# A change to a kernel

A Trainium2 kernel in raw Bass. Each change is traced through the code before it is run; then its result is given, and at the end why.

## The inputs

The reference program's inputs, by name, type and shape:

~~~text
x: float32 [16, 128, 256]
ctx_1024: float32 [16, 128, 256]
L0_attn_Wk: float32 [256, 256]
L0_attn_Wv: float32 [256, 256]
L0_attn_Wo: float32 [256, 256]
L0_attn_freqs: float32 [256]
L0_ffn_router_w: float32 [8, 256]
L0_ffn_up_proj: float32 [8, 256, 512]
L0_ffn_down_proj: float32 [8, 256, 256]
~~~

## The kernel

This version passes the check below. Parts that the changes do not touch are left out, as marked.

~~~python
from contextlib import ExitStack
import numpy as np
import concourse.bass as bass
from concourse import mybir
ALU = mybir.AluOpType
ACT = mybir.ActivationFunctionType
AX_X = mybir.AxisListType.X
F32 = mybir.dt.float32
F32R = mybir.dt.float32r
F16 = mybir.dt.float16
I32 = mybir.dt.int32
P = 128
B, T, D = 16, 128, 256
KC = D // P
PAIRS = B // 2
E, DH = 8, 256
TOPK = 2
# ... lines 18 to 20 left out
GAMMA = 0.96875
# ... lines 22 to 28 left out
SIN_MAX = 3.1415925
DVE_ROWS, POOL_ROWS, ACT_ROWS = range(0, 13), range(13, 20), range(20, TOPK * B)
C_DECAY, C_TRI, C_IDENT, C_ONE, C_ROW = 0, P, 2 * P, 3 * P, 3 * P + 1
C_PREF = C_ROW + P
C_CODE = C_PREF + E
C_END = C_CODE + TOPK * B
H_STRICT, H_ONES, H_ROW, H_CODE = 0, P, 2 * P, 3 * P
# ... lines 36 to 43 stand in the diff
BY_DVE = 6
HALF = 63.5
def shape_constants():
    i = np.arange(P)
    decay = np.where(i[:, None] >= i[None, :], GAMMA ** (i[None, :] - i[:, None]).astype(np.float64), 0.0)
    decay = decay / np.sqrt(decay.sum(1))[None, :] / np.sqrt(D)
    c = np.zeros((P, C_END), np.float32)
    c[:, C_DECAY:C_DECAY + P] = decay.T
    c[:, C_TRI:C_TRI + P] = i[:, None] <= i[None, :]
    c[:, C_IDENT:C_IDENT + P] = np.eye(P)
    c[:, C_ONE] = 1.0
    c[:, C_ROW:C_ROW + P] = i[None, :]
    c[:, C_PREF:C_PREF + E] = E - np.arange(E)[None, :]
# ... lines 57 to 65 left out
def decoder_block(nc, x, xT, ctxt, ctxT, wvT, woT, freq, routerT, weights, consts, halves, out):
    with ExitStack() as scope:
        def sb(name, shape, dt=F32):
            return scope.enter_context(nc.sbuf_tensor(name, shape, dt))
        def ps(name, shape, dt=F32):
            return scope.enter_context(nc.psum_tensor(name, shape, dt))
        def sem(name):
            return scope.enter_context(nc.semaphore(name))
        const = sb("const", [P, C_END])
        wv = sb("wv", [P, KC, D])
        wo = sb("wo", [P, KC, D])
        wr = sb("wr", [P, KC, E])
# ... lines 78 to 82 left out
        rotor = sb("rotor", [P, 2, 2, D])
# ... lines 84 to 86 left out
        w_in = [keep[:, s * W_END:(s + 1) * W_END] for s in range(2)]
        x_in = [keep[:, 2 * W_END + s * 2 * D:2 * W_END + (s + 1) * 2 * D].rearrange("p (q d) -> p q d", q=2)
                for s in range(2)]
        space = sb("space", [P, PAIRS * TOPK * 2 * D])
# ... lines 91 to 97 left out
        c_in = [work[:, 1, s, :].rearrange("p (q d) -> p q d", q=2) for s in range(2)]
        cT_in = [work[:, 2, s, :].rearrange("p (q k t) -> p q k t", q=2, k=KC) for s in range(2)]
        turned = work[:, 3, :, :].rearrange("p q (h d) -> p q h d", h=2)
        back = sb("back", [P, 2, 2, D])
        got = part_of_space(2 * KC * T).rearrange("p (q k t) -> p q k t", q=2, k=KC)
        st1 = sb("st1", [P, 2, 6])
        mv1 = sb("mv1", [P, 2, 2])
        sd1 = sb("sd1", [P, 2])
        rs1 = sb("rs1", [P, 2])
        x1 = [sb(f"x1_{s}", [P, 2, D]) for s in range(2)]
        x1T = sb("x1T", [P, 2, KC, T])
        att = sb("att", [P, 2, T])
        vabs = sb("vabs", [P, 2])
        vmax = sb("vmax", [P, 2])
        vinv = sb("vinv", [P, 2])
        cs = sb("cs", [P, 2, D])
        st2 = sb("st2", [P, 2, 6])
        mv2 = sb("mv2", [P, 2, 2])
        sd2 = sb("sd2", [P, 2])
        rs2 = sb("rs2", [P, 2])
        x2 = [sb(f"x2_{s}", [P, 2, D]) for s in range(2)]
        x2T = sb("x2T", [P, 2, KC, T])
        logits = sb("logits", [P, B, E])
        eps = sb("eps", [P, 1])
        unused = sb("unused", [P, 1])
        w_hi = sb("w_hi", [P, E, W_END], F32R)
        w_lo = sb("w_lo", [P, E, W_END], F32R)
        parts = sb("parts", [P, 4 * RING, KC, P], F32R)
        xT_hi, xT_lo = parts[:, 0:2, :, :], parts[:, 2:4, :, :]
        wv_hi, wv_lo = (parts[:, n:n + 2, :, :].rearrange("p a b c -> p (a b c)").rearrange("p (k d) -> p k d", k=KC)
                        for n in (4, 6))
        st3 = sb("st3", [P, PAIRS, 2, 6])
        mv3 = sb("mv3", [P, PAIRS, 2, 2])
# ... lines 131 to 136 stand in the diff
        seen = [logits, masked]
        shifted = sb("shifted", [P, TOPK, B])
        expd = sb("expd", [P, TOPK, B])
        top = sb("top", [P, TOPK, B])
        ties = sb("ties", [P, B, E])
        key = sb("key", [P, B, E])
        kmax = sb("kmax", [P, B])
        pick = sb("pick", [P, TOPK, B, E])
        chosen = sb("chosen", [P, B + 1, E], F16)
# ... lines 146 to 176 left out
        xs_hi, xs_lo, hid_hi, hid_lo = ([parts[:, RING * n + s, :, :] for s in range(RING)] for n in range(4))
        silu, hid = cs[:, 0, :], cs[:, 1, :]
        x2_dram = nc.dram_tensor("x2_dram", (N, ROW), F32, kind="Internal").ap()
        y_dram = nc.dram_tensor("y_dram", (TOPK * N, D), F32, kind="Internal").ap()
        x2_pairs = x2_dram.rearrange("(j t q) d -> j t q d", q=2, t=T)[:, :, :, 0:D]
        gate_rows = x2_dram.rearrange("(j t q) d -> t j q d", q=2, t=T)[:, :, :, D:ROW]
        y_pairs = y_dram.rearrange("(j t n) d -> j t (n d)", t=T, n=2 * TOPK)
        p_v = ps("p_v", [P, 2, D])
        p_c = ps("p_c", [P, 2, 2, D])
        p_y = ps("p_y", [P, 2, D])
        p_t = ps("p_t", [P, 2, KC, T])
        p_s = ps("p_s", [P, 2 * D])
# ... lines 189 to 200 stand in the diff
        p_ht = p_t[:, 0, :, :]
        p_down = [p_s[:, 0:D], p_a[:, 0, :], p_r[:, 0:D]]
        rs3_again = p_a[:, 1, 0:2 * PAIRS].rearrange("p (j q) -> p j q", q=2)
        tri = const[:, C_TRI:C_TRI + P]
        ident = const[:, C_IDENT:C_IDENT + P]
        decay = const[:, C_DECAY:C_DECAY + P].rearrange("p (a s) -> p a s", a=1).to_broadcast([P, 2, T])
        const_in, half_in, wv_in, proj_in, freq_in = (sem(n) for n in (
            "const_in", "half_in", "wv_in", "proj_in", "freq_in"))
        carried = sem("carried")
        w_ok = [sem(f"w_ok{s}") for s in range(2)]
        hi_ok, lo_ok = sem("hi_ok"), sem("lo_ok")
        gate_ok, row_no_ok, row_hot2_ok = sem("gate_ok"), sem("row_no_ok"), sem("row_hot2_ok")
        off_ok, row_hot3_ok = sem("off_ok"), sem("row_hot3_ok")
        route, shift_ok, exp_ok, chosen_ok, place_ok = (sem(n) for n in (
            "route", "shift_ok", "exp_ok", "chosen_ok", "place_ok"))
        row_hot_ok, tile_hot_ok, inv_ok, index_ok, x2_saved = (sem(n) for n in (
            "row_hot_ok", "tile_hot_ok", "inv_ok", "index_ok", "x2_saved"))
        xs_ok = [sem(f"xs_ok{s}") for s in range(HELD)]
        xt_ok, xhi_ok, xlo_ok, up_ok, silu_ok, hid_ok = (sem(n) for n in (
# ... lines 220 to 228 left out
        out_ok = sem("out_ok")
        x_ok = [sem(f"x_ok{s}") for s in range(2)]
        xT_ok = [sem(f"xT_ok{s}") for s in range(2)]
        c_ok = [sem(f"c_ok{s}") for s in range(2)]
        cT_ok = [sem(f"cT_ok{s}") for s in range(2)]
        zeros_ok, router_in = sem("zeros_ok"), sem("router_in")
        wvhi_ok, wvlo_ok, xThi_ok, xTlo_ok = (sem(n) for n in ("wvhi_ok", "wvlo_ok", "xThi_ok", "xTlo_ok"))
        angle_ok, sine_ok, cosine_ok, rotor_ok = (sem(n) for n in ("angle_ok", "sine_ok", "cosine_ok", "rotor_ok"))
        eps_ok = sem("eps_ok")
        clear_ok = sem("clear_ok")
        v_ok, turned_ok, sums_ok, back_ok, got_ok, y_ok = (sem(n) for n in (
            "v_ok", "turned_ok", "sums_ok", "back_ok", "got_ok", "y_ok"))
        r1_ok, st1_ok, mv1_ok, sd1_ok, rs1_ok, x1_ok = (sem(n) for n in (
            "r1_ok", "st1_ok", "mv1_ok", "sd1_ok", "rs1_ok", "x1_ok"))
        t1_ok, x1T_ok, sc_ok, att_ok, sum_ok, vabs_ok, vmax_ok, vinv_ok, cs_ok, av_ok = (sem(n) for n in (
            "t1_ok", "x1T_ok", "sc_ok", "att_ok", "sum_ok", "vabs_ok", "vmax_ok", "vinv_ok", "cs_ok", "av_ok"))
        r2_ok, st2_ok, mv2_ok, sd2_ok, rs2_ok, x2_ok = (sem(n) for n in (
# ... lines 246 to 251 stand in the diff
                step(i, i % 2, lambda k: 0 <= i + k < PAIRS)
            for i in range(first, 2):
                fixed(i)
# ... lines 255 to 262 stand in the diff
            for k in range(-1, TILES + 2):
                fixed(k)
        block = scope.enter_context(nc.Block())
        @block.sync
        def _(sp):
            def flat(v):
                names = "abcd"[:len(v.shape) - 1]
                return v.rearrange(f"p {' '.join(names)} -> p ({' '.join(names)})")
            def load(tile, src, ok, j, s):
                sp.dma_start(flat(tile[s]), src[bass.ds(j, 1), :, :].rearrange("a p n -> p (a n)")).then_inc(ok[s], 16)
            def step(i, s, has):
                if has(2):
                    if isinstance(i, int) and i == 0:
                        sp.wait_ge(v_ok, 1)
                    elif has(0):
                        sp.wait_ge(xTlo_ok, i)
# ... lines 279 to 286 left out
                if has(-2):
                    sp.wait_ge(x2_ok, i - 1)
                    sp.dma_start(x2_pairs[bass.ds(i - 2, 1), :, :, :].rearrange("a t q d -> t (a q) d"),
                                 x2[s][:]).then_inc(x2_out[s], 16)
                if has(1):
                    if has(-1):
                        sp.wait_ge(sc_ok, i)
                    load(cT_in, ctxT, cT_ok, i + 1, 1 - s)
                    if has(-1):
                        sp.wait_ge(cs_ok, i)
                    load(c_in, ctxt, c_ok, i + 1, 1 - s)
                if has(-2):
                    sp.wait_ge(x2_out[s], 8 * (i - s))
                    sp.sem_inc(x2_free, 1)
            sp.sem_inc(x2_free, 2)
            sp.dma_start(freqs[:], freq).then_inc(freq_in, 16)
            load(xT_in, xT, xT_ok, 0, 0)
            sp.dma_start(const[:], consts).then_inc(const_in, 16)
            sp.dma_start(wo[:], woT).then_inc(proj_in, 16)
            step(-1, 1, lambda k: k in (1, 2))
# ... lines 307 to 312 stand in the diff
                sp.dma_start(gate_rows[:, :, q, :], gate_pair[:].rearrange("p (j q) c -> p j q c", q=2)[:, :, q, :]).then_inc(
                    gates_saved, 16)
            for s in range(HELD):
                sp.wait_ge(put_ok[s], 16 * len(range(s, TILES, HELD)))
            for j in range(PAIRS):
                sp.dma_start(y_all[:, j, :, :, :].rearrange("p q c d -> p (q c d)"), y_pairs[j]).then_inc(y_back[j], 16)
            for j in range(PAIRS):
                if j < BY_DVE:
                    sp.wait_ge(res_ok, 2 * j + 2)
                    sp.dma_start(out[j], res[:, j, :, :].rearrange("p q d -> p (q d)")).then_inc(out_ok, 16)
                else:
                    sp.wait_ge(res_ok, BY_DVE + j + 1)
                    sp.dma_start(out[j][:, 0:D], res[:, j, 0, :]).then_inc(out_ok, 16)
                    sp.wait_ge(res2_ok, j - BY_DVE + 1)
                    sp.dma_start(out[j][:, D:], res[:, j, 1, :]).then_inc(out_ok, 16)
            sp.wait_ge(out_ok, 16 * (2 * PAIRS - BY_DVE))
        @block.tensor
        def _(pe):
            def keep_busy(matmuls, data, bank):
# ... lines 332 to 338 stand in the diff
                for n, (xT_part, wv_part) in enumerate(terms):
                    for k in range(KC):
                        last = nc.tensor.matmul(p_v[:, q, :], xT_part[:, q, k, :], wv_part[:, k, :],
                                                start=(n == k == 0), stop=(n == len(terms) - 1 and k == KC - 1))
                return last
# ... lines 344 to 355 stand in the diff
                        for h in range(2):
                            for k in range(KC):
                                last = nc.tensor.matmul(p_c[:, q, h, k * T:(k + 1) * T],
                                                        turned[:, q, h, k * P:(k + 1) * P], tri,
# ... lines 360 to 366 stand in the diff
                            last = nc.tensor.transpose(p_t[:, q, k, :], x1[1 - s][:, q, k * P:(k + 1) * P], ident)
                    last.then_inc(t1_ok, 1)
                if has(1):
                    first = not has(0)
                    if first:
                        pe.wait_ge(xT_ok[0], 16)
                    else:
                        pe.wait_ge(xTlo_ok, i + 1)
# ... lines 375 to 381 stand in the diff
                        pe.wait_ge(att_ok, i - 1)
                    for q in range(2):
                        for k in range(KC):
                            last = nc.tensor.matmul(scores[:, q, :], cT_in[1 - s][:, q, k, :], x1T[:, q, k, :],
                                                    start=(k == 0), stop=(k == KC - 1))
                    last.then_inc(sc_ok, 1)
# ... lines 388 to 394 stand in the diff
                                                start=True, stop=True)
                    last.then_inc(sum_ok, 1)
                if has(0):
                    pe.wait_ge(got_ok, i + 1)
                    for q in range(2):
                        for k in range(KC):
                            last = nc.tensor.matmul(p_y[:, q, :], got[:, q, k, :], wo[:, k, :],
# ... lines 402 to 409 stand in the diff
                    for q in range(2):
                        for k in range(KC):
# ... lines 412 to 418 stand in the diff
                    for q in range(2):
# ... lines 420 to 426 stand in the diff
                    for q in range(2):
                        for k in range(KC):
                            last = nc.tensor.matmul(plog[:, q, :], x2T[:, q, k, :], wr[:, k, :],
# ... lines 430 to 436 stand in the diff
            def above(b, new):
# ... lines 438 to 456 stand in the diff
                nc.tensor.matmul(p_inv, row_hot[:, n, :], tile_hot[:, n - ACT_ROWS[0], :],
                                 start=(n == ACT_ROWS[0]), stop=False)
            for n in DVE_ROWS:
                pe.wait_ge(row_hot_ok, n - DVE_ROWS[0] + 1)
                nc.tensor.matmul(p_inv, row_hot[:, n, :], tile_is[:, n, :], start=False, stop=False)
            for n in POOL_ROWS:
                pe.wait_ge(row_hot2_ok, n - POOL_ROWS[0] + 1)
# ... lines 464 to 470 stand in the diff
                for lhs, w in ((lhs_hi, w_hi), (lhs_hi, w_lo), (lhs_lo, w_hi)):
                    for k in range(KC):
                        last = nc.tensor.matmul(dst, lhs[:, k, :],
                                                w[:].rearrange("p e n -> p (e n)")[:, bass.ds(start + col + k * width, width)],
                                                start=(n == 0), stop=(n == 3 * KC - 1))
                        n += 1
                return last
            count = [0]
            def weights_at(k, name):
# ... lines 480 to 482 left out
                return pe.snap(register, donate=True, min_val=0, max_val=(E - 1) * W_END)
            def tile(k, at, has):
# ... lines 485 to 488 left out
                if has(1):
# ... lines 490 to 493 left out
                    for c in range(KC):
                        last = nc.tensor.transpose(p_xt[:, c, :], xs[s][:, c * P:(c + 1) * P], ident)
# ... lines 496 to 517 left out
        def _(dve):
# ... lines 519 to 552 left out
            def statistics(j, src, st, mv, r_ok, st_ok, mv_ok):
# ... lines 554 to 558 left out
                for q in range(2):
                    nc.vector.bn_aggr(mv[:, q, :], st[:, q, :]).then_inc(mv_ok, 1)
            def normalise(j, src, mv, sd, rs, dst, sd_ok, rs_ok, dst_ok):
                dve.wait_ge(sd_ok, j + 1)
                nc.vector.reciprocal(rs[:], sd[:]).then_inc(rs_ok, 1)
                dve.wait_ge(rs_ok, j + 1)
                for q in range(2):
                    last = nc.vector.tensor_scalar(dst[:, q, :], src[:, q, :], mv[:, q, 0:1], rs[:, q:q + 1],
                                                   ALU.subtract, ALU.mult)
                last.then_inc(dst_ok, 1)
            def turn(j):
                dve.wait_ge(v_ok, j + 1)
                for q in range(2):
                    last = nc.vector.tensor_tensor(
                        turned[:, q, :, :], p_v[:, q:q + 1, :].to_broadcast([P, 2, D]), rotor[:, 0, :, :], ALU.mult)
                last.then_inc(turned_ok, 1)
            links = [0]
            def link(ins):
# ... lines 577 to 597 stand in the diff
                    dve.wait_ge(av_ok, i - 1)
                    nc.vector.tensor_tensor(r2[:], p_a[:], x1[s][:], ALU.add).then_inc(r2_ok, 1)
                if has(-1):
                    normalise(i - 1, r1, mv1, sd1, rs1, x1[1 - s], sd1_ok, rs1_ok, x1_ok)
                if has(0):
                    dve.wait_ge(sums_ok, i + 1)
                    if isinstance(i, int) and i == 0:
                        dve.wait_ge(rotor_ok, 4)
                    if has(-1):
                        dve.wait_ge(got_ok, i)
                    for q in range(2):
                        last = nc.vector.tensor_tensor(back[:, q, :, :], p_c[:, q, :, :], rotor[:, 1, :, :], ALU.mult)
# ... lines 610 to 617 stand in the diff
                if has(-2):
                    dve.wait_ge(x2_free, i - 1)
                    normalise(i - 2, r2, mv2, sd2, rs2, x2[s], sd2_ok, rs2_ok, x2_ok)
                if has(-1):
                    dve.wait_ge(vabs_ok, i)
# ... lines 623 to 630 stand in the diff
                    turn(i + 1)
                    if isinstance(i, int) and i == -1:
                        arguments(1)
                if has(0):
                    dve.wait_ge(y_ok, i + 1)
                    dve.wait_ge(x_ok[s], 8 * (i - s) + 16)
# ... lines 637 to 642 stand in the diff
            nc.vector.tensor_tensor(shifted[:], top[:], top[:, 0:1, :].to_broadcast([P, TOPK, B]), ALU.subtract).then_inc(shift_ok, 1)
            dve.wait_ge(place_ok, 1)
            def both(a, b):
                links[0] += 2
                a.then_inc(route, 1)
                b.then_inc(route, 1)
                dve.wait_ge(route, links[0])
            both(nc.vector.tensor_tensor(placed[:], pick[:], p_place[:, 0:B, :].unsqueeze(1).to_broadcast([P, TOPK, B, E]),
                                         ALU.mult),
                 nc.vector.tensor_scalar(need[:], p_place[:, B, :], HALF, 1.0 / P, ALU.add, ALU.mult))
            both(nc.vector.tensor_reduce(rank[:], placed[:].rearrange("p c b e -> p (c b) e"), AX_X, ALU.add),
                 nc.vector.tensor_scalar(upto[0][:, E:], need[:], ROUND, -ROUND, ALU.add, ALU.add))
            def running(n):
                by = 2 ** n
                return nc.vector.tensor_tensor(upto[n + 1][:, E:], upto[n][:, E:], upto[n][:, E - by:2 * E - by], ALU.add)
            both(nc.vector.tensor_scalar(part[:], rank[:], -HALF, 1.0 / P, ALU.add, ALU.mult), running(0))
            both(nc.vector.tensor_scalar(tile_in[:], part[:], ROUND, -ROUND, ALU.add, ALU.add), running(1))
            nc.vector.scalar_tensor_tensor(row_no[:], tile_in[:], -float(P), rank[:], ALU.mult, ALU.add).then_inc(row_no_ok, 1)
# ... lines 661 to 741 left out
        def _(act):
# ... lines 743 to 755 left out
            def step(i, s, has):
                if has(-1):
# ... lines 758 to 760 left out
                    nc.scalar.activation(x1T[:], p_t[:], ACT.Copy).then_inc(x1T_ok, 1)
                if has(-2):
                    act.wait_ge(mv2_ok, 2 * i - 2)
                    nc.scalar.activation(sd2[:], mv2[:, :, 1], ACT.Sqrt, bias=eps[:]).then_inc(sd2_ok, 1)
                if has(-1):
                    act.wait_ge(sum_ok, i)
                    nc.scalar.activation(vabs[:], rowsum, ACT.Abs).then_inc(vabs_ok, 1)
                if has(2) and has(0):
                    act.wait_ge(xT_ok[s], 8 * (i - s) + 32)
                    act.wait_ge(v_ok, i + 2)
                    nc.scalar.activation(xT_hi, xT_in[s], ACT.Copy).then_inc(xThi_ok, 1)
                if has(0):
                    act.wait_ge(w_ok[s], 8 * (i - s) + 16)
                    nc.scalar.activation(w_hi[:, bass.ds(i, 1), :].rearrange("p a n -> p (a n)"), w_in[s],
                                         ACT.Copy).then_inc(hi_ok, 1)
                if has(-2):
                    act.wait_ge(t2_ok, i - 1)
                    nc.scalar.activation(x2T[:], p_t[:], ACT.Copy).then_inc(x2T_ok, 1)
# ... lines 779 to 784 stand in the diff
            act.wait_ge(row_no_ok, 2)
            for n in ACT_ROWS:
                nc.scalar.activation(off[:, n - ACT_ROWS[0], :], half[:, H_ROW:H_ROW + P], ACT.Abs,
                                     bias=row_neg[:, n:n + 1]).then_inc(off_ok, 1)
            act.wait_ge(off_ok, len(ACT_ROWS))
            nc.scalar.activation(row_hot[:, ACT_ROWS[0]:, :], off, ACT.Relu, bias=const[:, C_ONE:C_ONE + 1],
                                 scale=-1.0).then_inc(row_hot3_ok, 1)
            nc.scalar.activation(unused[:], eps[:], ACT.Silu)
            def tile(k, at, has):
                if has(1):
                    s, _ = at(1)
                    act.wait_ge(xt_ok, k + 2)
                    nc.scalar.activation(xs_hi[s], p_xt, ACT.Copy).then_inc(xhi_ok, 1)
# ... lines 798 to 800 left out
                    nc.scalar.activation(gate_at[:, k + 1:k + 2], first_pick[:, k + 1:k + 2], ACT.Identity,
                                         scale=gates[:, 1:2], bias=gates[:, 0:1]).then_inc(gate_at_ok, 1)
# ... lines 803 to 817 left out
            for j in range(PAIRS + 1):
# ... lines 819 to 821 left out
                if j > 0:
                    act.wait_ge(shift3_ok, j)
                    for q in range(2 if j <= BY_DVE else 1):
                        nc.scalar.activation(res[:, j - 1, q, :], res[:, j - 1, q, :], ACT.Identity,
                                             scale=rs3[:, j - 1, q:q + 1], bias=shift3[:, j - 1, q:q + 1]).then_inc(res_ok, 1)
        @block.gpsimd
        def _(pool):
# ... lines 829 to 832 left out
            def step(i, s, has):
                if has(0):
                    pool.wait_ge(back_ok, i + 1)
                    if has(-1):
                        pool.wait_ge(y_ok, i)
                    nc.gpsimd.tensor_tensor(got, back[:, :, 0, :].rearrange("p q (k t) -> p q k t", k=KC),
                                            back[:, :, 1, :].rearrange("p q (k t) -> p q k t", k=KC), ALU.add).then_inc(got_ok, 1)
                if has(-1):
                    pool.wait_ge(c_ok[1 - s], 8 * (i - 1 - (1 - s)) + 16)
                    pool.wait_ge(vinv_ok, i)
                    if has(-2):
                        pool.wait_ge(av_ok, i - 1)
                    for q in range(2):
                        last = nc.gpsimd.tensor_tensor(cs[:, q, :], c_in[1 - s][:, q, :], vinv[:, q:q + 1].to_broadcast([P, D]), ALU.mult)
                    last.then_inc(cs_ok, 1)
                if has(2):
                    pool.wait_ge(xThi_ok, i + 2)
                    nc.gpsimd.tensor_tensor(xT_lo, xT_in[s], xT_hi.bitcast(F32), ALU.subtract).then_inc(xTlo_ok, 1)
                if has(0):
                    pool.wait_ge(hi_ok, i + 1)
                    nc.gpsimd.tensor_tensor(w_lo[:, bass.ds(i, 1), :].rearrange("p a n -> p (a n)"), w_in[s],
# ... lines 854 to 859 stand in the diff
                nc.gpsimd.tensor_scalar(row_hot[:, n, :], half[:, H_ROW:H_ROW + P], row_no[:, n:n + 1],
                                        const[:, C_CODE + n:C_CODE + n + 1], ALU.is_equal, ALU.mult).then_inc(row_hot2_ok, 1)
            def gather(k):
                if k >= HELD:
                    pool.wait_ge(put_ok[k % HELD], 16 * (k // HELD))
                nc.gpsimd.indirect_dma_start(xs[k % HELD], None, x2_dram,
                                             bass.IndirectOffsetOnAxis(ap=gather_idx[:, k:k + 1], axis=0)).then_inc(
# ... lines 867 to 920 left out
    got = r.results[0]["out_0"]
    return got.reshape(PAIRS, P, 2, D).transpose(0, 2, 1, 3).reshape(B, T, D)
~~~

## The check

Each version is built for the chip and then run in the instruction-level simulator with its race detector on. The run must end, and the outputs must be finite and agree with the reference within bounds. A version can fail by a data race, a semaphore race, a deadlock, NaN or inf, wrong values, a read of memory that it has not written, or a refusal by the build. The simulator fills memory that was never written with NaN and refuses most reads of bytes that still belong to an earlier tile. The race detector takes semaphore waits and drains, with what follows from them, as order. Queue order serves between TensorE's matmuls and transposes, except in the row-tile case below; on another engine it does not order a compute instruction's write after an earlier compute instruction's read, whatever the distance. It also counts as data races, when nothing orders them, two engines on one PSUM bank and 32-partition quadrant, reads included; two matmuls from different row tiles of one tiling mode into one bank and quadrant; and two Pool instructions in which different Q7 cores both read or both write the same 16 partitions, the cores being counted from each operand's start partition. A wait on an engine's compute instruction covers its earlier compute instructions. Most reads of SBUF or PSUM bytes last written under another tensor's name are refused, padding included.

## Change 1, to the kernel above

~~~diff
--- before.py
+++ after.py
@@ -36,8 +36,7 @@
 H_END = H_CODE + TOPK * B
 W_UP, W_DOWN = 0, KC * 2 * DH
 W_END = W_DOWN + KC * D
-LATE = 4
-FILL = ((0, 3, 2, 0, 0), (7, 4, 3, 5, 0), (15, 0, 0, 0, 3))
+LATE = 6
 RING = 3
 ROW = D + TOPK
 HELD = 8
@@ -131,6 +130,7 @@
         sd3 = sb("sd3", [P, PAIRS, 2])
         rs3 = sb("rs3", [P, PAIRS, 2])
         shift3 = sb("shift3", [P, PAIRS, 2])
+        shift1, shift2 = sb("shift1", [P, 2]), sb("shift2", [P, 2])
         eps3 = sb("eps3", [P, 1])
         half = sb("half", [P, H_END], F16)
         masked = sb("masked", [P, B, E])
@@ -189,12 +189,16 @@
         p_a = ps("p_a", [P, 2, D])
         p_r = ps("p_r", [P, 2 * D])
         r1, r2 = p_y, p_a
+        p_t7 = p_c[:, 0, :, :].rearrange("p h (k t) -> p h k t", k=KC)
+        r1_7 = [p_y[:, 0, :], p_v[:, 0, :]]
+        r2_7 = [p_c[:, 1, 0, :], p_v[:, 0, :]]
+        plog_7 = p_c[:, 0, 0, 0:2 * E].rearrange("p (q e) -> p q e", q=2)
         scores = p_s[:, 0:2 * T].rearrange("p (q s) -> p q s", q=2)
         rowsum = p_r[:, 0:2]
         plog = p_r[:, 64:64 + 2 * E].rearrange("p (q e) -> p q e", q=2)
-        p_idle = [p_v[:, 0, 0:P], p_c[:, 0, 0, 0:P]]
+        p_idle = {"c": p_c[:, 0, 0, P:2 * P], "a": p_a[:, 0, 0:P]}
         step_angle, step_turns = [back[:, 0, 0, :], p_a[:, 0, :]], [turns[:, 0, :], p_a[:, 1, :]]
-        p_place = p_v[:].rearrange("p q d -> p (q d)")[:, 0:(B + 1) * E].rearrange("p (b e) -> p b e", e=E)
+        p_place = p_s[:, 0:(B + 1) * E].rearrange("p (b e) -> p b e", e=E)
         p_inv = p_y[:].rearrange("p q d -> p (q d)")[:, 0:TILES]
         p_up = [p_v[:], p_c[:, 0, :, :], p_c[:, 1, :, :]]
         p_xt = p_y[:].rearrange("p q d -> p (q d)")[:, 0:D].rearrange("p (k t) -> p k t", k=KC)
@@ -246,6 +250,9 @@
             "r2_ok", "st2_ok", "mv2_ok", "sd2_ok", "rs2_ok", "x2_ok"))
         t2_ok, x2T_ok, lg_ok, logits_ok = (sem(n) for n in ("t2_ok", "x2T_ok", "lg_ok", "logits_ok"))
         x2_free = sem("x2_free")
+        shift1_ok, x1b_ok, shift2_ok, x2b_ok, csb_ok, sum0_ok, first_back_ok, first_got_ok = (sem(n) for n in (
+            "shift1_ok", "x1b_ok", "shift2_ok", "x2b_ok", "csb_ok", "sum0_ok", "first_back_ok", "first_got_ok"))
+        last_av_ok, last_log_ok, last_t1_ok = sem("last_av_ok"), sem("last_log_ok"), sem("last_t1_ok")
         x2_out = [sem(f"x2_out{s}") for s in range(2)]
         def pipeline(engine, step, first=-1):
             def fixed(i):
@@ -255,8 +262,7 @@
             with engine.Fori(1, PAIRS // 2 - 1) as half:
                 step(2 * half, 0, lambda k: True)
                 step(2 * half + 1, 1, lambda k: True)
-            for i in range(PAIRS - 2, PAIRS + 2):
-                fixed(i)
+            fixed(PAIRS - 2)
         def tile_pipeline(step):
             def fixed(k):
                 step(k, lambda d: ((k + d) % RING, (k + d) // RING), lambda d: 0 <= k + d < TILES)
@@ -307,6 +313,13 @@
             sp.dma_start(wr[:], routerT).then_inc(router_in, 16)
             sp.dma_start(half[:], halves).then_inc(half_in, 16)
             pipeline(sp, step, 0)
+            for j in range(PAIRS - 3, PAIRS):
+                sp.wait_ge(x2_ok, j + 1)
+                if j == PAIRS - 1:
+                    sp.wait_ge(x2b_ok, 1)
+                sp.dma_start(x2_pairs[j:j + 1].rearrange("a t q d -> t (a q) d"), x2[j % 2][:]).then_inc(x2_out[j % 2], 16)
+                sp.wait_ge(x2_out[j % 2], 8 * (j - j % 2) + 16)
+                sp.sem_inc(x2_free, 1)
             sp.sem_inc(x2_saved, 1)
             sp.wait_ge(gate_ok, 2)
             for q in range(2):
@@ -332,7 +345,7 @@
                 for _ in range(matmuls):
                     nc.tensor.matmul(p_idle[bank], data, data, start=True, stop=True)
             pe.wait_ge(zeros_ok, 1)
-            keep_busy(7, key[:].rearrange("p b e -> p (b e)"), 1)
+            keep_busy(7, key[:].rearrange("p b e -> p (b e)"), "c")
             pe.wait_ge(wv_in, 16)
             def values(q, first):
                 terms = ((xT_in[0], wv),) if first else ((xT_hi, wv_hi), (xT_hi, wv_lo), (xT_lo, wv_hi))
@@ -344,12 +357,11 @@
             def step(i, s, has):
                 if isinstance(i, int) and i == 0:
                     pe.wait_ge(const_in, 16)
-                    keep_busy(8, ident, 1)
+                    keep_busy(8, ident, "c")
                     pe.wait_ge(proj_in, 16)
                     pe.wait_ge(wvlo_ok, 1)
                 if isinstance(i, int) and i == 1:
                     pe.wait_ge(router_in, 16)
-                idle = FILL[i - PAIRS + 1] if isinstance(i, int) and i >= PAIRS - 1 else (0, 0, 0, 0, 0)
                 if has(0):
                     pe.wait_ge(turned_ok, i + 1)
                     for q in range(2):
@@ -360,7 +372,6 @@
                                                         start=True, stop=True)
                     last.then_inc(sums_ok, 1)
                 if has(-1):
-                    keep_busy(idle[0], ident, 0)
                     pe.wait_ge(x1_ok, i)
                     for q in range(2):
                         for k in range(KC):
@@ -375,7 +386,6 @@
                         pe.wait_ge(turned_ok, i + 1)
                     values(0, first)
                 if has(-1):
-                    keep_busy(idle[1], ident, 0)
                     pe.wait_ge(cT_ok[1 - s], 8 * (i - 1 - (1 - s)) + 16)
                     pe.wait_ge(x1T_ok, i)
                     if has(-2):
@@ -388,7 +398,6 @@
                 if has(1):
                     values(1, first).then_inc(v_ok, 1)
                 if has(-1):
-                    keep_busy(idle[2], ident, 0)
                     pe.wait_ge(att_ok, i)
                     for q in range(2):
                         last = nc.tensor.matmul(rowsum[:, q:q + 1], att[:, q, :], const[:, C_ONE:C_ONE + 1],
@@ -402,8 +411,6 @@
                                                     start=(k == 0), stop=(k == KC - 1))
                     last.then_inc(y_ok, 1)
                 if has(-2):
-                    if not has(-1):
-                        keep_busy(idle[0], ident, 0)
                     pe.wait_ge(x2_ok, i - 1)
                     if has(-1):
                         pe.wait_ge(x1T_ok, i)
@@ -412,7 +419,6 @@
                             last = nc.tensor.transpose(p_t[:, q, k, :], x2[s][:, q, k * P:(k + 1) * P], ident)
                     last.then_inc(t2_ok, 1)
                 if has(-1):
-                    keep_busy(idle[3], ident, 0)
                     pe.wait_ge(cs_ok, i)
                     if has(-2):
                         pe.wait_ge(r2_ok, i - 1)
@@ -420,7 +426,6 @@
                         last = nc.tensor.matmul(p_a[:, q, :], att[:, q, :], cs[:, q, :], start=True, stop=True)
                     last.then_inc(av_ok, 1)
                 if has(-2):
-                    keep_busy(idle[4], ident, 0)
                     pe.wait_ge(x2T_ok, i - 1)
                     if has(-1):
                         pe.wait_ge(vabs_ok, i)
@@ -430,7 +435,78 @@
                                                     start=(k == 0), stop=(k == KC - 1))
                     last.then_inc(lg_ok, 1)
             pipeline(pe, step)
-            pe.wait_ge(half_in, 16)
+            def transposes(dst, src):
+                for q in range(2):
+                    for k in range(KC):
+                        last = nc.tensor.transpose(dst[:, q, k, :], src[:, q, k * P:(k + 1) * P], ident)
+                return last
+            def score(j):
+                for q in range(2):
+                    for k in range(KC):
+                        last = nc.tensor.matmul(scores[:, q, :], cT_in[j % 2][:, q, k, :], x1T[:, q, k, :],
+                                                start=(k == 0), stop=(k == KC - 1))
+                return last
+            def row_sums(dst):
+                for q in range(2):
+                    last = nc.tensor.matmul(dst[:, q:q + 1], att[:, q, :], const[:, C_ONE:C_ONE + 1],
+                                            start=True, stop=True)
+                return last
+            def residual(dst, src):
+                for q in range(2):
+                    nc.tensor.matmul(dst[q], ident, src[:, q, :], start=True, stop=False)
+            def router(dst):
+                for q in range(2):
+                    for k in range(KC):
+                        last = nc.tensor.matmul(dst[:, q, :], x2T[:, q, k, :], wr[:, k, :],
+                                                start=(k == 0), stop=(k == KC - 1))
+                return last
+            pe.wait_ge(turned_ok, 8)
+            for q in range(2):
+                for h in range(2):
+                    for k in range(KC):
+                        last = nc.tensor.matmul(p_c[:, q, h, k * T:(k + 1) * T], turned[:, q, h, k * P:(k + 1) * P], tri,
+                                                start=True, stop=True)
+                last.then_inc(sum0_ok if q == 0 else sums_ok, 1)
+            pe.wait_ge(x1_ok, 7)
+            transposes(p_t, x1[0]).then_inc(t1_ok, 1)
+            pe.wait_ge(x_ok[1], 64)
+            residual(r1_7, x_in[1])
+            for q in range(2):
+                pe.wait_ge(first_got_ok if q == 0 else got_ok, 1 if q == 0 else 8)
+                for k in range(KC):
+                    last = nc.tensor.matmul(r1_7[q], got[:, q, k, :], wo[:, k, :], start=False, stop=(k == KC - 1))
+            last.then_inc(y_ok, 1)
+            pe.wait_ge(cT_ok[0], 64)
+            pe.wait_ge(x1T_ok, 7)
+            pe.wait_ge(att_ok, 6)
+            score(6).then_inc(sc_ok, 1)
+            keep_busy(2, ident, "c")
+            pe.wait_ge(att_ok, 7)
+            pe.wait_ge(logits_ok, 5)
+            row_sums(rowsum).then_inc(sum_ok, 1)
+            keep_busy(1, ident, "c")
+            pe.wait_ge(x1_ok, 8)
+            pe.wait_ge(x1b_ok, 1)
+            transposes(p_t7, x1[1]).then_inc(t1_ok, 1)
+            residual(r2_7, x1[1])
+            pe.wait_ge(cT_ok[1], 64)
+            pe.wait_ge(x1T_ok, 8)
+            score(7).then_inc(sc_ok, 1)
+            pe.wait_ge(cs_ok, 7)
+            for q in range(2):
+                last = nc.tensor.matmul(p_y[:, q, :], att[:, q, :], cs[:, q, :], start=True, stop=True)
+            last.then_inc(av_ok, 1)
+            pe.wait_ge(att_ok, 8)
+            pe.wait_ge(vabs_ok, 7)
+            row_sums(rowsum).then_inc(sum_ok, 1)
+            pe.wait_ge(x2_ok, 6)
+            transposes(p_t, x2[1]).then_inc(t2_ok, 1)
+            keep_busy(3, ident, "c")
+            pe.wait_ge(cs_ok, 8)
+            pe.wait_ge(csb_ok, 1)
+            for q in range(2):
+                last = nc.tensor.matmul(r2_7[q], att[:, q, :], cs[:, q, :], start=False, stop=True)
+            last.then_inc(av_ok, 1)
             def before(first, end, new):
                 return nc.tensor.matmul(p_place[:, first:end, :], half[:, H_STRICT:H_STRICT + P], chosen[:, first:end, :],
                                         start=new, stop=True, skip_group_check=True)
@@ -438,19 +514,34 @@
                 return nc.tensor.matmul(p_place[:, b + 1:, :], half[:, H_ONES:H_ONES + P],
                                         chosen[:, b:b + 1, :].to_broadcast([P, B - b, E]),
                                         start=new, stop=True, skip_group_check=True)
+            pe.wait_ge(half_in, 16)
             pe.wait_ge(chosen_ok, 2)
             before(0, 1, True)
             above(0, True)
             before(1, B - LATE, False)
             for b in range(1, B - LATE):
                 above(b, False)
-            keep_busy(5, ident, 1)
+            pe.wait_ge(x2T_ok, 6)
+            pe.wait_ge(x2_ok, 7)
+            transposes(p_t, x2[0]).then_inc(t2_ok, 1)
+            pe.wait_ge(vabs_ok, 8)
+            router(plog).then_inc(lg_ok, 1)
+            keep_busy(1, ident, "c")
+            pe.wait_ge(x2_ok, 8)
+            pe.wait_ge(x2b_ok, 1)
+            pe.wait_ge(x2T_ok, 7)
+            transposes(p_t, x2[1]).then_inc(t2_ok, 1)
+            pe.wait_ge(logits_ok, 6)
+            router(plog).then_inc(lg_ok, 1)
+            pe.wait_ge(x2T_ok, 8)
+            router(plog_7).then_inc(lg_ok, 1)
+            keep_busy(8, ident, "a")
             pe.wait_ge(chosen_ok, 3)
             before(B - LATE, B, False)
             for b in range(B - LATE, B):
                 last = above(b, False)
             last.then_inc(place_ok, 1)
-            keep_busy(20, ident, 1)
+            keep_busy(20, ident, "a")
             pe.wait_ge(row_hot3_ok, 1)
             pe.wait_ge(tile_hot_ok, 1)
             for n in ACT_ROWS:
@@ -464,7 +555,7 @@
                 last = nc.tensor.matmul(p_inv, row_hot[:, n, :], tile_is[:, n, :],
                                         start=False, stop=(n == POOL_ROWS[-1]))
             last.then_inc(inv_ok, 1)
-            keep_busy(12, ident, 1)
+            keep_busy(12, ident, "a")
             pe.wait_ge(index_ok, 1)
             def split_product(dst, lhs_hi, lhs_lo, col, width, start):
                 n = 0
@@ -577,21 +668,26 @@
                 links[0] += 1
                 ins.then_inc(route, 1)
                 dve.wait_ge(route, links[0])
-            def select(first, end, c):
+            def select(first, end, c, parts=range(6)):
                 b = slice(first, end)
                 def over_e(v):
                     return v.unsqueeze(2).to_broadcast([P, end - first, E])
                 pref = const[:, C_PREF:C_PREF + E].unsqueeze(1).to_broadcast([P, end - first, E])
-                dve.wait_ge(logits_ok, end // 2)
-                link(nc.vector.tensor_reduce(top[:, c, b], seen[c][:, b, :], AX_X, ALU.max))
-                link(nc.vector.tensor_tensor(ties[:, b, :], seen[c][:, b, :], over_e(top[:, c, b]), ALU.is_equal))
-                link(nc.vector.tensor_tensor(key[:, b, :], ties[:, b, :], pref, ALU.mult))
-                link(nc.vector.tensor_reduce(kmax[:, b], key[:, b, :], AX_X, ALU.max))
-                link(nc.vector.tensor_tensor(pick[:, c, b, :], key[:, b, :], over_e(kmax[:, b]), ALU.is_equal))
-                if c == 0:
+                if 0 in parts:
+                    dve.wait_ge(logits_ok, end // 2)
+                    link(nc.vector.tensor_reduce(top[:, c, b], seen[c][:, b, :], AX_X, ALU.max))
+                if 1 in parts:
+                    link(nc.vector.tensor_tensor(ties[:, b, :], seen[c][:, b, :], over_e(top[:, c, b]), ALU.is_equal))
+                if 2 in parts:
+                    link(nc.vector.tensor_tensor(key[:, b, :], ties[:, b, :], pref, ALU.mult))
+                if 3 in parts:
+                    link(nc.vector.tensor_reduce(kmax[:, b], key[:, b, :], AX_X, ALU.max))
+                if 4 in parts:
+                    link(nc.vector.tensor_tensor(pick[:, c, b, :], key[:, b, :], over_e(kmax[:, b]), ALU.is_equal))
+                if 5 in parts and c == 0:
                     link(nc.vector.scalar_tensor_tensor(masked[:, b, :], pick[:, 0, b, :], -MASKED, logits[:, b, :],
                                                         ALU.mult, ALU.add))
-                else:
+                if 5 in parts and c == 1:
                     nc.vector.tensor_tensor(chosen[:, b, :], pick[:, 0, b, :], pick[:, 1, b, :], ALU.add).then_inc(chosen_ok, 1)
             def step(i, s, has):
                 if has(-2):
@@ -610,8 +706,6 @@
                     last.then_inc(back_ok, 1)
                 if has(-2):
                     statistics(i - 2, r2, st2, mv2, r2_ok, st2_ok, mv2_ok)
-                if isinstance(i, int) and i == PAIRS:
-                    select(0, B - LATE, 0)
                 if has(-1):
                     dve.wait_ge(sc_ok, i)
                     nc.vector.tensor_tensor(att[:], scores, decay, ALU.mult).then_inc(att_ok, 1)
@@ -623,8 +717,6 @@
                     nc.vector.tensor_scalar(vmax[:], vabs[:], 1.0, None, ALU.max).then_inc(vmax_ok, 1)
                     dve.wait_ge(vmax_ok, i)
                     nc.vector.reciprocal(vinv[:], vmax[:]).then_inc(vinv_ok, 1)
-                if isinstance(i, int) and i == PAIRS:
-                    select(0, B - LATE, 1)
                 if has(1):
                     if isinstance(i, int) and i == -1:
                         dve.wait_ge(rotor_ok, 2)
@@ -637,6 +729,80 @@
                     nc.vector.tensor_tensor(r1[:], p_y[:], x_in[s], ALU.add).then_inc(r1_ok, 1)
                     statistics(i, r1, st1, mv1, r1_ok, st1_ok, mv1_ok)
             pipeline(dve, step)
+            def root(sd, rs, sd_ok, rs_ok, j):
+                dve.wait_ge(sd_ok, j + 1)
+                nc.vector.reciprocal(rs[:], sd[:]).then_inc(rs_ok, 1)
+                dve.wait_ge(rs_ok, j + 1)
+            def offset(shift, mv, rs, shift_ok):
+                nc.vector.scalar_tensor_tensor(shift[:], mv[:, :, 0], -1.0, rs[:], ALU.mult, ALU.mult).then_inc(shift_ok, 1)
+            def first_half(dst, src, mv, rs, dst_ok):
+                nc.vector.tensor_scalar(dst[:, 0, :], src[0], mv[:, 0, 0:1], rs[:, 0:1],
+                                        ALU.subtract, ALU.mult).then_inc(dst_ok, 1)
+            def stats(src, st, st_ok):
+                for q in range(2):
+                    nc.vector.bn_stats(st[:, q, :], src[q]).then_inc(st_ok, 1)
+            def moments(j, st, mv, st_ok, mv_ok):
+                dve.wait_ge(st_ok, 2 * j + 2)
+                for q in range(2):
+                    nc.vector.bn_aggr(mv[:, q, :], st[:, q, :]).then_inc(mv_ok, 1)
+            early = B - LATE
+            normalise(6, r1, mv1, sd1, rs1, x1[0], sd1_ok, rs1_ok, x1_ok)
+            dve.wait_ge(sum0_ok, 1)
+            dve.wait_ge(got_ok, 7)
+            nc.vector.tensor_tensor(back[:, 0, :, :], p_c[:, 0, :, :], rotor[:, 1, :, :], ALU.mult).then_inc(first_back_ok, 1)
+            select(0, early, 0, (0,))
+            dve.wait_ge(sums_ok, 8)
+            nc.vector.tensor_tensor(back[:, 1, :, :], p_c[:, 1, :, :], rotor[:, 1, :, :], ALU.mult).then_inc(back_ok, 1)
+            select(0, early, 0, (1, 2))
+            dve.wait_ge(av_ok, 6)
+            nc.vector.tensor_tensor(r2[:], p_a[:], x1[1][:], ALU.add).then_inc(r2_ok, 1)
+            dve.wait_ge(r2_ok, 6)
+            stats([r2[:, q, :] for q in range(2)], st2, st2_ok)
+            moments(5, st2, mv2, st2_ok, mv2_ok)
+            dve.wait_ge(y_ok, 8)
+            stats(r1_7, st1, st1_ok)
+            moments(7, st1, mv1, st1_ok, mv1_ok)
+            dve.wait_ge(sc_ok, 7)
+            nc.vector.tensor_tensor(att[:], scores, decay, ALU.mult).then_inc(att_ok, 1)
+            root(sd1, rs1, sd1_ok, rs1_ok, 7)
+            offset(shift1, mv1, rs1, shift1_ok)
+            first_half(x1[1], r1_7, mv1, rs1, x1_ok)
+            select(0, early, 0, (3,))
+            dve.wait_ge(vabs_ok, 7)
+            nc.vector.tensor_scalar(vmax[:], vabs[:], 1.0, None, ALU.max).then_inc(vmax_ok, 1)
+            select(0, early, 0, (4,))
+            dve.wait_ge(vmax_ok, 7)
+            nc.vector.reciprocal(vinv[:], vmax[:]).then_inc(vinv_ok, 1)
+            select(0, early, 0, (5,))
+            root(sd2, rs2, sd2_ok, rs2_ok, 5)
+            offset(shift2, mv2, rs2, shift2_ok)
+            select(0, early, 1, (0, 1, 2, 3, 4, 5))
+            dve.wait_ge(sc_ok, 8)
+            dve.wait_ge(av_ok, 7)
+            nc.vector.tensor_tensor(att[:], scores, decay, ALU.mult).then_inc(att_ok, 1)
+            nc.vector.tensor_tensor(r1[:], p_y[:], x1[0][:], ALU.add).then_inc(r2_ok, 1)
+            dve.wait_ge(vabs_ok, 8)
+            nc.vector.tensor_scalar(vmax[:], vabs[:], 1.0, None, ALU.max).then_inc(vmax_ok, 1)
+            dve.wait_ge(vmax_ok, 8)
+            nc.vector.reciprocal(vinv[:], vmax[:]).then_inc(vinv_ok, 1)
+            dve.wait_ge(r2_ok, 7)
+            stats([r1[:, q, :] for q in range(2)], st2, st2_ok)
+            dve.wait_ge(vinv_ok, 8)
+            dve.wait_ge(c_ok[1], 64)
+            nc.vector.tensor_scalar(cs[:, 1, :], c_in[1][:, 1, :], vinv[:, 1:2], None, ALU.mult).then_inc(csb_ok, 1)
+            dve.wait_ge(x2_ok, 6)
+            moments(6, st2, mv2, st2_ok, mv2_ok)
+            root(sd2, rs2, sd2_ok, rs2_ok, 6)
+            offset(shift2, mv2, rs2, shift2_ok)
+            dve.wait_ge(av_ok, 8)
+            stats(r2_7, st1, st1_ok)
+            dve.wait_ge(x1b_ok, 1)
+            moments(8, st1, mv1, st1_ok, mv1_ok)
+            root(sd1, rs1, sd1_ok, rs1_ok, 8)
+            offset(shift1, mv1, rs1, shift1_ok)
+            dve.wait_ge(x2_free, 8)
+            dve.wait_ge(x2_ok, 7)
+            first_half(x2[1], r2_7, mv1, rs1, x2_ok)
             for c in range(TOPK):
                 select(B - LATE, B, c)
             dve.wait_ge(clear_ok, 4)
@@ -779,6 +945,57 @@
                     act.wait_ge(lg_ok, i - 1)
                     nc.scalar.activation(logits[:, bass.ds(2 * (i - 2), 2), :], plog, ACT.Copy).then_inc(logits_ok, 1)
             pipeline(act, step)
+            def normalised(q, dst, src, rs, shift):
+                return nc.scalar.activation(dst[:, q, :], src, ACT.Identity, scale=rs[:, q:q + 1], bias=shift[:, q:q + 1])
+            act.wait_ge(mv1_ok, 14)
+            nc.scalar.activation(sd1[:], mv1[:, :, 1], ACT.Sqrt, bias=eps[:]).then_inc(sd1_ok, 1)
+            act.wait_ge(w_ok[1], 64)
+            nc.scalar.activation(w_hi[:, PAIRS - 1, :], w_in[1], ACT.Copy).then_inc(hi_ok, 1)
+            act.wait_ge(t1_ok, 7)
+            nc.scalar.activation(x1T[:], p_t[:], ACT.Copy).then_inc(x1T_ok, 1)
+            act.wait_ge(mv1_ok, 16)
+            nc.scalar.activation(sd1[:], mv1[:, :, 1], ACT.Sqrt, bias=eps[:]).then_inc(sd1_ok, 1)
+            act.wait_ge(shift1_ok, 1)
+            normalised(1, x1[1], r1_7[1], rs1, shift1).then_inc(x1b_ok, 1)
+            act.wait_ge(sum_ok, 7)
+            nc.scalar.activation(vabs[:], rowsum, ACT.Abs).then_inc(vabs_ok, 1)
+            act.wait_ge(mv2_ok, 12)
+            nc.scalar.activation(sd2[:], mv2[:, :, 1], ACT.Sqrt, bias=eps[:]).then_inc(sd2_ok, 1)
+            act.wait_ge(t1_ok, 8)
+            nc.scalar.activation(x1T[:], p_t7, ACT.Copy).then_inc(x1T_ok, 1)
+            act.wait_ge(shift2_ok, 1)
+            act.wait_ge(x2_free, 6)
+            normalised(0, x2[1], r2[:, 0, :], rs2, shift2)
+            normalised(1, x2[1], r2[:, 1, :], rs2, shift2).then_inc(x2_ok, 1)
+            act.wait_ge(sum_ok, 8)
+            act.wait_ge(vmax_ok, 7)
+            nc.scalar.activation(vabs[:], rowsum, ACT.Abs).then_inc(vabs_ok, 1)
+            act.wait_ge(c_ok[1], 64)
+            act.wait_ge(vinv_ok, 8)
+            nc.scalar.activation(cs[:, 0, :], c_in[1][:, 0, :], ACT.Copy, scale=vinv[:, 0:1]).then_inc(cs_ok, 1)
+            act.wait_ge(t2_ok, 6)
+            nc.scalar.activation(x2T[:], p_t[:], ACT.Copy).then_inc(x2T_ok, 1)
+            act.wait_ge(mv2_ok, 14)
+            nc.scalar.activation(sd2[:], mv2[:, :, 1], ACT.Sqrt, bias=eps[:]).then_inc(sd2_ok, 1)
+            act.wait_ge(shift2_ok, 2)
+            act.wait_ge(x2_free, 7)
+            normalised(0, x2[0], r1[:, 0, :], rs2, shift2)
+            normalised(1, x2[0], r1[:, 1, :], rs2, shift2).then_inc(x2_ok, 1)
+            act.wait_ge(mv1_ok, 18)
+            nc.scalar.activation(sd1[:], mv1[:, :, 1], ACT.Sqrt, bias=eps[:]).then_inc(sd1_ok, 1)
+            act.wait_ge(t2_ok, 7)
+            act.wait_ge(lg_ok, 6)
+            nc.scalar.activation(x2T[:], p_t[:], ACT.Copy).then_inc(x2T_ok, 1)
+            act.wait_ge(shift1_ok, 2)
+            act.wait_ge(x2_free, 8)
+            normalised(1, x2[1], r2_7[1], rs1, shift1).then_inc(x2b_ok, 1)
+            nc.scalar.activation(logits[:, 10:12, :], plog, ACT.Copy).then_inc(logits_ok, 1)
+            act.wait_ge(t2_ok, 8)
+            act.wait_ge(lg_ok, 7)
+            nc.scalar.activation(x2T[:], p_t[:], ACT.Copy).then_inc(x2T_ok, 1)
+            nc.scalar.activation(logits[:, 12:14, :], plog, ACT.Copy).then_inc(logits_ok, 1)
+            act.wait_ge(lg_ok, 8)
+            nc.scalar.activation(logits[:, 14:16, :], plog_7, ACT.Copy).then_inc(logits_ok, 1)
             act.wait_ge(shift_ok, 1)
             nc.scalar.activation(expd[:], shifted[:], ACT.Exp).then_inc(exp_ok, 1)
             act.wait_ge(half_in, 16)
@@ -854,6 +1071,22 @@
                                             w_hi[:, bass.ds(i, 1), :].rearrange("p a n -> p (a n)").bitcast(F32),
                                             ALU.subtract).then_inc(lo_ok, 1)
             pipeline(pool, step)
+            for q in range(2):
+                pool.wait_ge(first_back_ok if q == 0 else back_ok, 1 if q == 0 else 8)
+                if q == 0:
+                    pool.wait_ge(y_ok, 7)
+                nc.gpsimd.tensor_tensor(got[:, q, :, :], back[:, q, 0, :].rearrange("p (k t) -> p k t", k=KC),
+                                        back[:, q, 1, :].rearrange("p (k t) -> p k t", k=KC), ALU.add).then_inc(
+                                            first_got_ok if q == 0 else got_ok, 1)
+            pool.wait_ge(hi_ok, 8)
+            nc.gpsimd.tensor_tensor(w_lo[:, PAIRS - 1, :], w_in[1], w_hi[:, PAIRS - 1, :].bitcast(F32),
+                                    ALU.subtract).then_inc(lo_ok, 1)
+            pool.wait_ge(c_ok[0], 64)
+            pool.wait_ge(vinv_ok, 7)
+            pool.wait_ge(av_ok, 6)
+            for q in range(2):
+                last = nc.gpsimd.tensor_tensor(cs[:, q, :], c_in[0][:, q, :], vinv[:, q:q + 1].to_broadcast([P, D]), ALU.mult)
+            last.then_inc(cs_ok, 1)
             pool.wait_ge(half_in, 16)
             pool.wait_ge(row_no_ok, 1)
             for n in POOL_ROWS:
~~~

### Trace

1. Hunks in order.
 - Constants: `LATE = 6`, `FILL` removed.
 - SBUF: `shift1`, `shift2` ([P,2] each).
 - PSUM views: `p_t7`, `r1_7`, `r2_7`, `plog_7`; `p_idle` becomes a dict; `p_place` moves from `p_v` to `p_s`.
 - Eleven semaphores, three of them unused.
 - `pipeline` ends at `fixed(PAIRS - 2)`, i.e. i = 6.
 - SP: three tail stores.
 - PE: filler calls removed, explicit tail for pairs 5 to 7, placement matmuls interleaved.
 - DVE: `select` split into parts, selects leave `step`, explicit tail.
 - ACT and Pool: explicit tails.

2. State after step 6: `sums_ok` 7, `v_ok` 8, `turned_ok` 8, `t1_ok` 6, `sc_ok` 6, `y_ok` 7, `t2_ok` 5, `av_ok` 6, `lg_ok` 5, `x1_ok` 6, `att_ok` 6, `x2_ok` 5, `logits_ok` 5, `got_ok` 7, `cs_ok` 6. The tail owes pair 7's sums onward, pair 6's x1 onward and pair 5's r2 onward. The loads of `w_in` and `x_in` are in left-out SP lines; the printed `has(1)` loads of c and cT cover pair 7 at i = 6.

3. Banks of 2 KiB: `p_v` one; `p_c[:,0]` and `p_c[:,1]` one each; `p_y`, `p_t`, `p_s`, `p_a`, `p_r` one each. So `p_t7`, `plog_7` and idle "c" share C0; `r2_7` is C1 and V; `r1_7` is Y and V. `r1` and `r2` are themselves Y and A, so normalisation reads PSUM.

4. Do pair 7's sums race with readers? PE waits `turned_ok` 8, after DVE's `back` of pair 6. DVE reads C0 after `sum0_ok` while PE writes C1; different banks. Pool's first half waits `first_back_ok` and `y_ok` 7, its second `back_ok` 8. Closed.

5. `residual(r1_7, x_in[1])` opens groups in Y and V. Y's last reader is normalise(6), covered by `x1_ok` 7; V's is turn(7), covered by `turned_ok` 8. The PSUM page says a start clears bits over its bank; no other start lands in Y or V before the `got` matmuls with `start=False`. `x_ok[1]` 64 = 8*6+16. Operands are SBUF fp32, 256 columns. Closed.

6. Idle "c" then writes C0. DVE's read of C0 is behind `first_back_ok`, Pool, `first_got_ok`, which PE has waited on. Closed.

7. Pair 7's x1: DVE `stats(r1_7)` reads Y and V, then `first_half` reads Y only, while ACT reads V after `shift1_ok`. `moments` waits `st1_ok` 16, so the V reads are complete before `shift1_ok`. Overwriting `x1[1]` needs pair 5's residual add finished: `dve.wait_ge(r2_ok, 6)`. PE's transpose of pair 5 is covered by `y_ok` 8. Closed.

8. PE waits `x1_ok` 8 and `x1b_ok` 1, transposes into C0, and writes `residual(r2_7, x1[1])` into C1 and V. C1's reader is behind `got_ok` 8; V's ACT reader is behind `x1b_ok`. ACT copies `p_t7` to `x1T` after `t1_ok` 8; PE's next idle "c" comes after `x1T_ok` 8. Closed.

9. Pair 6's AV goes to Y. DVE's last Y read is `first_half`, behind `x1_ok` 8. DVE then adds `x1[0]` in place after `av_ok` 7. `att` is overwritten only after `sc_ok` 8 and `av_ok` 7, which cover both its PE readers. Closed.

10. `cs` for pair 7 is split: ACT half 0 (`cs_ok`), DVE half 1 (`csb_ok`). Can the wait `cs_ok` 7 be met by ACT's increment? ACT waits `vinv_ok` 8, DVE made it after `av_ok` 7, and PE made that after `cs_ok` 7. The increments are ordered. The overwrite is behind `av_ok` 7 as well. `x2_ok` alternates between DVE (1–5), ACT (6, 7) and DVE (8); `dve.wait_ge(x2_ok, 7)` orders the last.

11. Statistics reuse on DVE, where queue order does not cover a write after a read. `st1` for the call numbered 8: the earlier `bn_aggr` is behind `sd1_ok` 8. `mv1`, `rs1`, `shift1`: ACT's reads are behind `x1b_ok` 1, DVE's behind `x1_ok` 8 through PE. `mv2`, `rs2`, `shift2` for pair 6: `dve.wait_ge(x2_ok, 6)`. `st2` for pair 6: `sd2_ok` 6. `vmax` for pair 7: `av_ok` 7 implies Pool saw `vinv_ok` 7. Counts: `mv1_ok` 14, 16, 18 and `mv2_ok` 12, 14 match ACT's waits.

12. x2 slots: `x2_free` is 2 plus completed stores, so 7 after SP step 6. Pair 5 needs 6, pair 6 needs 7, pair 7 needs 8, which SP gives after storing pair 5. `x2_out[1]` for j=5 is 48, `x2_out[0]` for j=6 is 64, `x2_out[1]` for j=7 is 64. Pair 7's store also waits `x2b_ok`.

13. Last AV accumulates into C1 and V. The intervening `keep_busy(3, ident, "c")` starts in C0, so it clears no bits of C1 or V. DVE then reads both for stats; afterwards it reads C1 while ACT reads V after `shift1_ok` 2. Closed.

14. `p_place` in `p_s`: `score` is its last previous writer, and PE has waited `att_ok` 8. Its accumulation stays open across transposes in T, routers in R and C0, idle in C0 and A; none starts in S. Pair 0's columns are not accumulated after `above(0, True)`. With LATE 6 the late range is 10 to 15; b = 15 broadcasts one row into column 16. Early columns 0 to 9 need `logits_ok` 5, already held. `p_down[0]` shares S only after `index_ok`.

15. Routers: pair 5 into `plog` after `vabs_ok` 8; pair 6 after `logits_ok` 6; pair 7 into C0, read after `lg_ok` 8. `x2T` is overwritten after `lg_ok` 6 and then 7. Idle "a" in A needs ACT's pair 5 read of `r2` done: `x2_ok` 6. Closed.

16. Deadlock walk. PE at `att_ok` 7 needs DVE's att, issued once `sc_ok` 7 is up. DVE at `vabs_ok` 7 needs ACT past `shift1_ok` 1 and `sum_ok` 7, both supplied. ACT at `t1_ok` 8 needs `x1b_ok`, its own earlier work. ACT at `shift2_ok` 1 follows DVE's root of pair 5 and does not need `sc_ok` 8. PE at `cs_ok` 8 needs ACT after `sum_ok` 8, already issued. PE at `chosen_ok` 2 needs the early selection, placed before DVE's `sc_ok` 8 wait; the other increment is in left-out lines. PE at `x2_ok` 8 needs `x2_free` 8, and at `x2b_ok` 1 and `x2T_ok` 7 right after it ACT's `x2T` 7, both independent of it. No cycle.

17. New operands: DVE takes at most one PSUM tensor in each new op; Pool touches SBUF only; ACT uses per-partition scale and bias as the ScalarE page allows. `select` keeps its links, so `key` and `kmax` are ordered between parts. New SBUF is 16 bytes per partition.

18. Weighing: no printed line leaves an access unordered. The riskiest is the reuse of `p_v` for `r1_7` and then `r2_7`, closed by `pe.wait_ge(x1b_ok, 1)` and `act.wait_ge(shift1_ok, 2)`. Remaining doubt lies in left-out SP loads and any left-out wait on a total that the tail no longer reaches, such as `r1_ok` 8. The forecast is a pass.

Verdict before the run: it passes the check (chance of passing: 80 in 100).

### Result

The version passed the check. It also gave the right result on a Trainium2 chip.

## Why change 1 passed

A near version failed with a data race:

~~~text
RaceCondition: Single-core race (core 0)
READ(space) without proper synchronization with prior op WRITE(space) that updates c_ok1 to 64, but this READ only waited on c_ok1 >= 48. The prior op is SDMA packets on HWDGE queue of SP (qSPDynamicHW) engines 0,1,2,3,4,5,6,7,8,9,10,11,12,13,14,15 (#49 on engine 0).
Prior Instruction I-166 :  SP DMACopy wait:S[cs_ok]>=6 out=[dt.float32@space_set+1536:[[8192, 128], [1, 512]]] in=[dt.float32@in_ctxt_set+458752:[[512, 128], [1, 512]]] queue=qSPDynamicHW mode=Copy oob_is_err=True cce_op=AluOpType.bypass single_packet=False ant_dge_precooked=True  update:S[c_ok1]+=16
[cut]
~~~

From that version to this one:

~~~diff
--- before.py
+++ after.py
@@ -971,4 +971,5 @@
             act.wait_ge(vmax_ok, 7)
             nc.scalar.activation(vabs[:], rowsum, ACT.Abs).then_inc(vabs_ok, 1)
+            act.wait_ge(c_ok[1], 64)
             act.wait_ge(vinv_ok, 8)
             nc.scalar.activation(cs[:, 0, :], c_in[1][:, 0, :], ACT.Copy, scale=vinv[:, 0:1]).then_inc(cs_ok, 1)
~~~

The pass depends on ACT's wait on `c_ok[1]`, which splitting pair 7's `cs` made necessary. Before the split Pool alone read `c_in`, behind its own `c_ok` wait. Now ACT scales half 0 and DVE half 1, so each engine must know that the last load into `c_in[1]` has landed. SP's step i = 6 issues that load after `cs_ok` 6, which matches I-166. Loads 1, 3, 5 and 7 use this slot at 16 each, so the full count is 64.

In the near version ACT lacked `act.wait_ge(c_ok[1], 64)`. Its wait on `vinv_ok` 8 does not supply the count: DVE's own `dve.wait_ge(c_ok[1], 64)` comes after the reciprocal that raises `vinv_ok`. The printed chain carries only 48, likely from Pool's wait for pair 5, 8 * 4 + 16. The message reports exactly that: a read of `space` behind `c_ok1 >= 48` against a write that makes it 64. The reader's name is cut; it is likely ACT's `cs[:, 0, :]` instruction, the only one whose wait differs.

The deciding rule is in the message and the DMA page: only the full count shows that a transfer has landed. The version passed the simulator and, separately, gave the right result on a chip; no chip run of the near version is shown.

The trace in hindsight. Step 10 came closest to the deciding place: it ordered the two `cs_ok` increments and the overwrite of `cs`, but not the read of `c_in[1]` against its load, and it never quoted ACT's `c_ok[1]` wait. Step 18 ranked `p_v` reuse as riskiest; the near run points to `c_in[1]`.

Step 14 is false in "Pair 0's columns are not accumulated after `above(0, True)`". Pair 0 holds b = 0 and 1, and `before(1, B - LATE, False)` then accumulates into b = 1; only the b = 0 columns stay untouched.

The other counts hold on recount. Step 18's open doubts, left-out SP loads and left-out waits, rested on unprinted lines; the pass settles them for this check.

To carry over. When work that one engine did is split between engines, check that each new reader of a DMA-filled buffer has the load's full count, by its own wait or through a semaphore raised after another engine's wait on it.
